# A change to a kernel

A Trainium2 kernel in raw Bass for eight cores. Each change is traced through the code before it is run; then its result is given, and at the end why.

## The inputs

From the reference program:

~~~python
kernel_name = 'mk_adj_resnorm_d1_adj_r2_12a254'
_drawn_inputs = setup_inputs
def setup_inputs(seed: int=0):
    np.random.seed(seed)
    _w = jnp.asarray
    def _rec_inputs():
        import jax
        import jax.numpy as jnp
        _gk = jax.random.key(seed)
        x = 7.22e-05 + 1 * jax.random.normal(jax.random.fold_in(_gk, 1), (4096, 512), jnp.float32)
        _a = jax.random.bernoulli(jax.random.fold_in(_gk, 2), 0.00195312, (4096, 4096))
        _a = jnp.logical_or(_a, jnp.swapaxes(_a, -1, -2))
        _a = jnp.logical_or(_a, jnp.eye(4096, dtype=bool))
        _af = _a.astype(jnp.float32)
        adj = _af
        return (x, adj)
    x, adj = _rec_inputs()
    def _L0_gnn_setup():
        import jax, jax.numpy as jnp
        import numpy as np
        N = 4096
        D = 512
        key = jax.random.key(seed)
        ks = jax.random.split(key, 13)
        w_scale = 1.0 / np.sqrt(D)
        inp = {'query': jax.random.normal(ks[0], (N, D), dtype=jnp.float32), 'key': jax.random.normal(ks[1], (N, D), dtype=jnp.float32), 'value': jax.random.normal(ks[2], (N, D), dtype=jnp.float32), 'adj_matrix': jax.random.randint(ks[3], (N, N), 0, 2).astype(jnp.float32), 'Wq': jax.random.normal(ks[4], (D, D), dtype=jnp.float32) * w_scale, 'bq': jax.random.normal(ks[5], (D,), dtype=jnp.float32) * 0.01, 'Wk': jax.random.normal(ks[6], (D, D), dtype=jnp.float32) * w_scale, 'bk': jax.random.normal(ks[7], (D,), dtype=jnp.float32) * 0.01, 'Wv': jax.random.normal(ks[8], (D, D), dtype=jnp.float32) * w_scale, 'bv': jax.random.normal(ks[9], (D,), dtype=jnp.float32) * 0.01, 'Wm': jax.random.normal(ks[10], (D, D), dtype=jnp.float32) * w_scale, 'bm': jax.random.normal(ks[11], (D,), dtype=jnp.float32) * 0.01}
        return inp
    _L0_gnn_all = _L0_gnn_setup()
    _L0_gnn_in = {k: v for k, v in _L0_gnn_all.items() if k in ('key', 'value', 'Wq', 'bq', 'Wk', 'bk', 'Wv', 'bv', 'Wm', 'bm')}
    del _L0_gnn_all
    return {'x': x, 'adj': adj, 'L0_gnn_key': _L0_gnn_in['key'], 'L0_gnn_value': _L0_gnn_in['value'], 'L0_gnn_Wq': _L0_gnn_in['Wq'], 'L0_gnn_bq': _L0_gnn_in['bq'], 'L0_gnn_Wk': _L0_gnn_in['Wk'], 'L0_gnn_bk': _L0_gnn_in['bk'], 'L0_gnn_Wv': _L0_gnn_in['Wv'], 'L0_gnn_bv': _L0_gnn_in['bv'], 'L0_gnn_Wm': _L0_gnn_in['Wm'], 'L0_gnn_bm': _L0_gnn_in['bm']}
def setup_inputs(seed=0):
    import zlib
    import numpy as np
    out = dict(_drawn_inputs(seed))
    spreads = {}
    factors = {'L0_gnn_bq': 64.0, 'L0_gnn_bk': 64.0, 'L0_gnn_bv': 6.107, 'L0_gnn_bm': 5.687}
    for name, (base, spread) in spreads.items():
        noise = np.random.default_rng([zlib.crc32(name.encode()), seed]).standard_normal(out[name].shape)
        drawn = base * np.exp(spread * noise) if base else spread * noise
        out[name] = jnp.asarray(drawn.astype(out[name].dtype))
    for name, factor in factors.items():
        out[name] = (out[name] * factor).astype(out[name].dtype)
    return out
~~~

## The kernel

This version passes the check below.

~~~python
from contextlib import ExitStack
import concourse.bass as bass
from concourse import mybir
ALU = mybir.AluOpType
ACT = mybir.ActivationFunctionType
AX = mybir.AxisListType
F32 = mybir.dt.float32
F32R = mybir.dt.float32r
ADD_PARTITIONS = bass.bass_isa.ReduceOp.add
CORES = 8
P = 128
N = 4096
D = 512
ROWS = N // CORES
G = ROWS // P
C = D // P
W = 512
PIECES = W // P
NB = N // W
KT = N // P
PAIR = 2
PAIRS = KT // PAIR
BLOCK_PAIRS = PIECES // PAIR
SCORE_UNITS = [(PAIR * u, PAIR) for u in range(PAIRS - 1)] + [(KT - 2, 1), (KT - 1, 1)]
VALUE_UNITS = [(0, 1), (1, 1)] + [(PAIR * u, PAIR) for u in range(1, PAIRS)]
VALUE_FIRST = {first: w for w, (first, _) in enumerate(VALUE_UNITS)}
MASK = 1e9
SCALE = 1.0 / float(N) ** 0.5 / MASK
CUT = 1e-5 / MASK
EPS = 1e-5
SLOTS = 3
WM = 2
WV = NB + 1
V0 = WV + 1
ITEMS = V0 + NB
START = 3
ADJ_SLOTS = 2
BANKS = 8
P_RING = 4
MAGS = 2
WARM_FLAT, WARM_UP = 2, 10
TURN_AT, SPREAD_AT = (2, 1), (2, 3)
TURN_BANK, TOP_BANK = 0, 1
WVM_BANKS = (4, 5, 6, 7)
O_BANKS = (0, 2, 3, 4)
WHOLE, HALVES = slice(0, D), (slice(0, D // 2), slice(D // 2, D))
OUT_PARTS = [(0, WHOLE, 7), (1, WHOLE, 1), (2, WHOLE, 6), (3, HALVES[0], 5), (3, HALVES[1], 0)]
STATS, EPS_TUPLE = 6, 3
STAT_WIDTH = 2 * STATS + EPS_TUPLE
EPS_AT = (STATS, STATS, STATS, 2 * STATS)
WVM_SPLITS = {3: 1, 12: 2, 13: 3}
BM_UNIT, X_UNIT = 3, 8
def gnn_attention(nc, xw, x, adj, Wk, Wv, WmT, keyT, value, biases, bm, ident_in, out):
    x_t = x.rearrange("(g p) d -> p g d", p=P)
    out_t = out.rearrange("(g p) d -> p g d", p=P)
    wv_t, wm_t = (w.rearrange("(c p) d -> p c d", p=P) for w in (Wv, WmT))
    value_t = value.rearrange("(b k p) d -> b p k d", k=PIECES, p=P)
    with ExitStack() as ctx:
        def sb(name, shape, dt=F32, where=ctx):
            return where.enter_context(nc.sbuf_tensor(name, [P] + shape, dt))
        def sem(name):
            return ctx.enter_context(nc.semaphore(name))
        bank = ctx.enter_context(nc.psum_tensor("bank", [P, BANKS, W], F32))
        ident = sb("ident", [P])
        ratio, noise = sb("ratio", [P]), sb("noise", [P])
        bias_c = sb("bias_c", [3, C])
        bk_scaled, bq_bk = sb("bk_scaled", [C]), sb("bq_bk", [C])
        bq_bk_sum = sb("bq_bk_sum", [1])
        min_col = sb("min_col", [G])
        rinv = sb("rinv", [G])
        stats, mean_var = sb("stats", [G, STAT_WIDTH]), sb("mean_var", [G, 2])
        minus_half, rs, shift = (sb(n, [G]) for n in ("minus_half", "rs", "shift"))
        raw = [sb(f"raw{k}", [PIECES, W]) for k in range(SLOTS)]
        hi = [sb(f"hi{k}", [PIECES, W], F32R) for k in range(SLOTS)]
        lo = [sb(f"lo{k}", [PIECES, W], F32R) for k in range(SLOTS)]
        mag = sb("mag", [MAGS, PAIR, ROWS])
        with ExitStack() as score_phase:
            qp_h, qp_l = (sb(n, [C, ROWS], F32R, score_phase) for n in ("qp_h", "qp_l"))
            adj_s = sb("adj_s", [ADJ_SLOTS, PIECES, ROWS], F32, score_phase)
            minima = sb("minima", [PAIR, ROWS], F32, score_phase)
            r_rows = sb("r_rows", [ROWS], F32, score_phase)
        o_h, o_l = sb("o_h", [C, ROWS], F32R), sb("o_l", [C, ROWS], F32R)
        wvm_h, wvm_l = sb("wvm_h", [C, D], F32R), sb("wvm_l", [C, D], F32R)
        sums = sb("sums", [PAIR, ROWS])
        bm_row = sb("bm_row", [D])
        with ExitStack() as early:
            wk_s = sb("wk_s", [C, D], F32, early)
            wk_h, wk_l = (sb(n, [C, D], F32R, early) for n in ("wk_h", "wk_l"))
            xw_s = sb("xw_s", [C, ROWS + D], F32, early)
            xt_s, wq_s = xw_s[:, :, 0:ROWS], xw_s[:, :, ROWS:]
            wq_h, wq_l = (sb(n, [C, D], F32R, early) for n in ("wq_h", "wq_l"))
            xt_h, xt_l = (sb(n, [C, ROWS], F32R, early) for n in ("xt_h", "xt_l"))
            q_h, q_l = (sb(n, [C, ROWS], F32R, early) for n in ("q_h", "q_l"))
            q_bk = sb("q_bk", [C, ROWS], F32, early)
        p_h, p_l = sb("p_h", [P_RING, ROWS], F32R), sb("p_l", [P_RING, ROWS], F32R)
        with ExitStack() as before_y:
            wm_h = sb("wm_h", [C, D], F32R, before_y)
        y = sb("y", [G, D])
        wm_l = sb("wm_l", [C, D], F32R)
        vb, vb_rows = sb("vb", [D]), sb("vb_rows", [D])
        row_sum = sums[:, 1]
        t_s = sb("t_s", [KT, ROWS])
        xt0_in, wq0_in = sem("xt0_in"), sem("wq0_in")
        xw_in = [sem(f"xw_in{c}") for c in range(1, C)]
        wk_in = [sem(f"wk_in{c}") for c in range(C)]
        bias_in, bm_in, ident_in_sem, x_in = sem("bias_in"), sem("bm_in"), sem("ident_in"), sem("x_in")
        block_in = [sem(f"block_in{k}") for k in range(SLOTS)]
        adj_in = [sem(f"adj_in{k}") for k in range(ADJ_SLOTS)]
        out_stored, last_stored = sem("out_stored"), sem("last_stored")
        xt_hi, xt_lo = sem("xt_hi"), sem("xt_lo")
        wq_hi, wq_lo = sem("wq_hi"), sem("wq_lo")
        wk_hi, wk_lo = sem("wk_hi"), sem("wk_lo")
        piece_hi, piece_lo = sem("piece_hi"), sem("piece_lo")
        noise_set = sem("noise_set")
        q_done, q_hi, q_lo = sem("q_done"), sem("q_hi"), sem("q_lo")
        qp_done, qp_hi, qp_lo = sem("qp_done"), sem("qp_hi"), sem("qp_lo")
        bias_op, q_bk_done = sem("bias_op"), sem("q_bk_done")
        r_done, seeded = sem("r_done"), sem("seeded")
        scored, weighted = sem("scored"), sem("weighted")
        mag_done, masked = sem("mag_done"), sem("masked")
        min_part, min_turned, min_done = sem("min_part"), sem("min_turned"), sem("min_done")
        min_spread = sem("min_spread")
        wvm_done, wvm_hi, wvm_lo = sem("wvm_done"), sem("wvm_hi"), sem("wvm_lo")
        vb_part = sem("vb_part")
        vb_spread, xb_done = sem("vb_spread"), sem("xb_done")
        shifted, exp_done = sem("shifted"), sem("exp_done")
        ph_done, pl_done, pv_done = sem("ph_done"), sem("pl_done"), sem("pv_done")
        summed, row_sums, rinv_done = sem("summed"), sem("row_sums"), sem("rinv_done")
        own_sums = sem("own_sums")
        o_done, o_hi, o_lo = sem("o_done"), sem("o_hi"), sem("o_lo")
        projected, y_done, stats_done = sem("projected"), sem("y_done"), sem("stats_done")
        var_ready, half_set, eps_set = sem("var_ready"), sem("half_set"), sem("eps_set")
        root_done, shift_ready = sem("root_done"), sem("shift_ready")
        scaled, normed = sem("scaled"), sem("normed")
        block = ctx.enter_context(nc.Block())
        def ring(item):
            return item if item < WM else item - 1
        def parts(item):
            return (wm_h, wm_l) if item == WM else (hi[ring(item) % SLOTS], lo[ring(item) % SLOTS])
        def key_item(b):
            return b if b < WM else b + 1
        def consumed(place):
            if place < NB:
                return scored, PIECES * (place + 1)
            if place == NB:
                return wvm_done, C
            return pv_done, PIECES * (place - NB)
        @block.sync
        def _(sp):
            def load_block(item):
                if item >= SLOTS:
                    sp.wait_ge(piece_lo, BLOCK_PAIRS * (item - SLOTS + 1))
                if item == WM + SLOTS:
                    sp.wait_ge(vb_part, C)
                src = (wm_t if item == WM else keyT[ring(item)] if item < WV else wv_t if item == WV
                       else value_t[item - V0])
                sp.dma_start(raw[item % SLOTS][:], src).then_inc(block_in[item % SLOTS], 16)
            def load_adj(b):
                if b >= ADJ_SLOTS:
                    sp.wait_ge(weighted, BLOCK_PAIRS * (b - ADJ_SLOTS + 1))
                sp.dma_start(adj_s[:, b % ADJ_SLOTS], adj[b]).then_inc(adj_in[b % ADJ_SLOTS], 16)
            sp.dma_start(xt_s[:, 0], xw[0][:, 0:ROWS]).then_inc(xt0_in, 16)
            sp.dma_start(wq_s[:, 0], xw[0][:, ROWS:]).then_inc(wq0_in, 16)
            for c in range(1, C):
                sp.dma_start(xw_s[:, c], xw[c]).then_inc(xw_in[c - 1], 16)
            sp.dma_start(bias_c[:], biases).then_inc(bias_in, 16)
            for c in range(C):
                sp.dma_start(wk_s[:, c], Wk[c * P:(c + 1) * P]).then_inc(wk_in[c], 16)
            for item in range(START):
                load_block(item)
            load_adj(0)
            sp.dma_start(ident[:], ident_in).then_inc(ident_in_sem, 16)
            load_adj(1)
            for item in range(START, 2 * START):
                load_block(item)
            for b in range(NB):
                if b + ADJ_SLOTS < NB:
                    load_adj(b + ADJ_SLOTS)
                load_block(b + 2 * START)
            sp.wait_ge(seeded, PAIRS)
            sp.dma_start(bm_row[0:1], bm).then_inc(bm_in, 16)
            sp.wait_ge(wvm_done, C)
            sp.dma_start(y[:], x_t).then_inc(x_in, 16)
            for item in range(NB + 2 * START, ITEMS):
                load_block(item)
            for g in range(G - 1):
                sp.wait_ge(normed, g + 1)
                sp.dma_start(out_t[:, g], y[:, g]).then_inc(out_stored, 16)
            sp.wait_ge(scaled, 1)
            sp.dma_start(out_t[:, G - 1, HALVES[0]], y[:, G - 1, HALVES[0]]).then_inc(out_stored, 16)
            sp.wait_ge(out_stored, 16 * G)
            sp.wait_ge(last_stored, 16)
        @block.tensor
        def _(pe):
            def times(dst, a, b, start, stop):
                (ah, al), (bh, bl) = a, b
                pe.matmul(dst, ah, bh, start=start, stop=False, skip_group_check=True)
                pe.matmul(dst, ah, bl, start=False, stop=False, skip_group_check=True)
                return pe.matmul(dst, al, bh, start=False, stop=stop, skip_group_check=True)
            def cols(k):
                return slice(k * P, (k + 1) * P)
            ones = nc.const_aps.tensor(1.0, [P, P], F32)
            for _ in range(WARM_FLAT):
                pe.matmul(bank[:, 0, 0:P], ones, ones, start=True, stop=True)
            pe.wait_ge(noise_set, 2)
            for _ in range(WARM_UP):
                pe.matmul(bank[:, 0, 0:P], noise[:], noise[:], start=True, stop=True)
            for c in range(C):
                if c < C - 1:
                    pe.wait_ge(xt_hi, c + 1)
                    for o in range(C):
                        pe.wait_ge(wq_hi, c + 1)
                        pe.matmul(bank[:, 4 + o], wq_h[:, c, cols(o)], xt_h[:, c], start=c == 0, stop=False,
                                  skip_group_check=True)
                    pe.wait_ge(xt_lo, c + 1)
                    for o in range(C):
                        pe.matmul(bank[:, 4 + o], wq_h[:, c, cols(o)], xt_l[:, c], start=False, stop=False,
                                  skip_group_check=True)
                    pe.wait_ge(wq_lo, c + 1)
                    for o in range(C):
                        pe.matmul(bank[:, 4 + o], wq_l[:, c, cols(o)], xt_h[:, c], start=False, stop=False,
                                  skip_group_check=True)
                else:
                    pe.wait_ge(xt_lo, c + 1)
                    pe.wait_ge(wq_lo, c + 1)
                    for o in range(C):
                        times(bank[:, 4 + o], (wq_h[:, c, cols(o)], wq_l[:, c, cols(o)]), (xt_h[:, c], xt_l[:, c]),
                              False, True).then_inc(q_done, 1)
            for o in range(C):
                pe.wait_ge(wk_lo, o + 1)
                pe.wait_ge(q_lo, o + 1)
                for d in range(C):
                    mm = times(bank[:, d], (wk_h[:, o, cols(d)], wk_l[:, o, cols(d)]),
                               (q_h[:, o], q_l[:, o]), o == 0, o == C - 1)
                    if o == C - 1:
                        mm.then_inc(qp_done, 1)
            for kt in range(KT):
                b, piece = divmod(kt, PIECES)
                k_h, k_l = parts(key_item(b))
                if kt % PAIR == 0:
                    pe.wait_ge(seeded, kt // PAIR + 1)
                if kt % PIECES == 0:
                    pe.wait_ge(piece_lo, BLOCK_PAIRS * (key_item(b) + 1))
                for c in range(C):
                    if kt == 0:
                        pe.wait_ge(qp_lo, c + 1)
                    mm = times(bank[:, (kt + 4) % BANKS], (k_h[:, c, cols(piece)], k_l[:, c, cols(piece)]),
                               (qp_h[:, c], qp_l[:, c]), False, c == C - 1)
                mm.then_inc(scored, 1)
            pe.wait_ge(ident_in_sem, 16)
            wv_h, wv_l = parts(WV)
            for i in range(C):
                pe.wait_ge(weighted, PAIRS - 4 + i // PAIR + 1)
                for c in range(C):
                    if i == 0 and c % PAIR == 0:
                        pe.wait_ge(piece_lo, BLOCK_PAIRS * WV + c // PAIR + 1)
                    if (i, c) == TURN_AT:
                        pe.wait_ge(min_part, len(SCORE_UNITS))
                        for g in range(G):
                            mm = pe.transpose(bank[:, TURN_BANK, cols(g)], minima[:, 0, cols(g)], ident[:])
                        mm.then_inc(min_turned, 1)
                    if (i, c) == SPREAD_AT:
                        pe.wait_ge(min_done, 1)
                        for g in range(G):
                            mm = pe.transpose(bank[:, TOP_BANK, cols(g)], min_col[:, g:g + 1].broadcast_to([P, P]),
                                              ident[:])
                        mm.then_inc(min_spread, 1)
                    mm = times(bank[:, WVM_BANKS[i]], (wv_h[:, c, cols(i)], wv_l[:, c, cols(i)]),
                               (wm_h[:, c], wm_l[:, c]), c == 0, c == C - 1)
                mm.then_inc(wvm_done, 1)
            for kt in range(KT):
                j, piece = divmod(kt, PIECES)
                v_h, v_l = parts(V0 + j)
                if kt in VALUE_FIRST:
                    pe.wait_ge(pl_done, VALUE_FIRST[kt] + 1)
                if piece % PAIR == 0:
                    pe.wait_ge(piece_lo, BLOCK_PAIRS * (V0 + j) + piece // PAIR + 1)
                for d in range(C):
                    if kt == 0 and d == C - 1:
                        pe.wait_ge(wvm_lo, 1)
                    mm = times(bank[:, O_BANKS[d]], (v_h[:, piece, cols(d)], v_l[:, piece, cols(d)]),
                               (p_h[:, kt % P_RING], p_l[:, kt % P_RING]), kt == 0, kt == KT - 1)
                    if kt == KT - 1:
                        mm.then_inc(o_done, 1)
                if kt < KT - 1:
                    mm.then_inc(pv_done, 1)
            pe.wait_ge(wvm_lo, C)
            for k, (g, out_cols, to) in enumerate(OUT_PARTS):
                for d in range(C):
                    if k == 0:
                        pe.wait_ge(o_lo, d + 1)
                    mm = times(bank[:, to, out_cols], (o_h[:, d, cols(g)], o_l[:, d, cols(g)]),
                               (wvm_h[:, d, out_cols], wvm_l[:, d, out_cols]), d == 0, d == C - 1)
                mm.then_inc(projected, 1)
        @block.scalar
        def _(act):
            def split_pieces(item, h):
                k = item % SLOTS
                if h == 0:
                    act.wait_ge(block_in[k], 16 * (item // SLOTS + 1))
                    if item > SLOTS:
                        act.wait_ge(*consumed(ring(item) - SLOTS))
                two = slice(PAIR * h, PAIR * (h + 1))
                act.activation(parts(item)[0][:, two], raw[k][:, two], ACT.Copy).then_inc(piece_hi, 1)
            def seed(u):
                if u == 0:
                    act.wait_ge(r_done, 1)
                    act.wait_ge(q_lo, C)
                    act.wait_ge(q_bk_done, C)
                elif u == 2:
                    act.wait_ge(qp_lo, C)
                elif u >= 4:
                    act.wait_ge(weighted, u - 4 + 1)
                first = (PAIR * u + 4) % BANKS
                act.activation(bank[:, first:first + PAIR], r_rows[:].unsqueeze(1).broadcast_to([P, PAIR, ROWS]),
                               ACT.Copy).then_inc(seeded, 1)
            act.wait_ge(xt0_in, 16)
            act.activation(xt_h[:, 0], xt_s[:, 0], ACT.Copy).then_inc(xt_hi, 1)
            for c in range(1, C):
                act.wait_ge(xw_in[c - 1], 16)
                act.activation(xt_h[:, c], xt_s[:, c], ACT.Copy).then_inc(xt_hi, 1)
            def round_wk(o):
                act.wait_ge(wk_in[o], 16)
                act.activation(wk_h[:, o], wk_s[:, o], ACT.Copy).then_inc(wk_hi, 1)
            def round_q(o):
                act.wait_ge(q_done, o + 1)
                act.activation(q_h[:, o], bank[:, 4 + o], ACT.Identity, bias=bias_c[:, 0, o:o + 1]).then_inc(q_hi, 1)
            round_wk(0)
            round_wk(1)
            act.wait_ge(bias_in, 16)
            for o in range(C):
                round_q(o)
            round_wk(2)
            round_wk(3)
            for item in range(WM):
                for h in range(BLOCK_PAIRS):
                    split_pieces(item, h)
            seed(0)
            for d in range(C):
                act.wait_ge(qp_done, d + 1)
                act.activation(qp_h[:, d], bank[:, d], ACT.Copy, scale=SCALE).then_inc(qp_hi, 1)
            seed(1)
            seed(2)
            seed(3)
            for h in range(BLOCK_PAIRS):
                split_pieces(WM, h)
            for i, (kt, count) in enumerate(SCORE_UNITS):
                if i < PAIRS:
                    split_pieces(START + i // BLOCK_PAIRS, i % BLOCK_PAIRS)
                act.wait_ge(weighted, i + 1)
                if i >= MAGS:
                    act.wait_ge(masked, i - MAGS + 1)
                act.activation(mag[:, i % MAGS, 0:count], t_s[:, kt:kt + count], ACT.Abs).then_inc(mag_done, 1)
                if i + 4 < PAIRS:
                    seed(i + 4)
            def exp(w):
                kt, count = VALUE_UNITS[w]
                act.wait_ge(shifted, w + 1)
                act.activation(t_s[:, kt:kt + count], t_s[:, kt:kt + count], ACT.Exp,
                               scale=-MASK).then_inc(exp_done, 1)
            def split_p(w):
                kt, count = VALUE_UNITS[w]
                act.wait_ge(exp_done, w + 1)
                if kt >= P_RING:
                    act.wait_ge(pv_done, kt + count - P_RING)
                ring = slice(kt % P_RING, kt % P_RING + count)
                act.activation(p_h[:, ring], t_s[:, kt:kt + count], ACT.Copy).then_inc(ph_done, 1)
            def split_wvm(i):
                act.wait_ge(wvm_done, i + 1)
                act.activation(wvm_h[:, i], bank[:, WVM_BANKS[i]], ACT.Copy).then_inc(wvm_hi, 1)
            split_wvm(0)
            exp(0)
            split_p(0)
            exp(1)
            split_p(1)
            exp(2)
            for w in range(1, len(VALUE_UNITS)):
                if w > 1:
                    split_p(w)
                if 1 < w < len(VALUE_UNITS) - 1:
                    exp(w + 1)
                if V0 + 1 + (w - 1) // BLOCK_PAIRS < ITEMS:
                    split_pieces(V0 + 1 + (w - 1) // BLOCK_PAIRS, (w - 1) % BLOCK_PAIRS)
                if w in WVM_SPLITS:
                    split_wvm(WVM_SPLITS[w])
            for d in range(C):
                act.wait_ge(o_done, d + 1)
                act.activation(o_h[:, d], bank[:, O_BANKS[d]], ACT.Copy).then_inc(o_hi, 1)
            for g in range(G - 1):
                act.wait_ge(shift_ready, g + 1)
                act.activation(y[:, g], y[:, g], ACT.Identity, bias=shift[:, g:g + 1],
                               scale=rs[:, g:g + 1]).then_inc(normed, 1)
            act.wait_ge(scaled, 2)
            act.dma_start(out_t[:, G - 1, HALVES[1]], y[:, G - 1, HALVES[1]]).then_inc(last_stored, 16)
            act.wait_ge(last_stored, 16)
        @block.gpsimd
        def _(pool):
            pool.wait_ge(wq_lo, C - 1)
            pool.memset(minus_half[:], -0.5).then_inc(half_set, 1)
            pool.wait_ge(q_bk_done, C)
            pool.partition_all_reduce(r_rows[:], q_bk[:, C - 1], P, ADD_PARTITIONS).then_inc(r_done, 1)
            pool.wait_ge(vb_part, C + 1)
            pool.partition_all_reduce(vb_rows[:], vb[:], P, ADD_PARTITIONS).then_inc(vb_spread, 1)
            pool.wait_ge(summed, len(VALUE_UNITS) - 1)
            pool.partition_all_reduce(row_sum, sums[:, 0], P, ADD_PARTITIONS).then_inc(row_sums, 1)
            pool.wait_ge(half_set, 1)
            for g in range(G):
                one = slice(g, g + 1)
                pool.wait_ge(var_ready, g + 1)
                pool.tensor_tensor(rs[:, one], mean_var[:, g, 1:2], minus_half[:, one], ALU.pow).then_inc(root_done, 1)
                if g < G - 1:
                    pool.wait_ge(root_done, g + 1)
                    pool.tensor_scalar(shift[:, one], mean_var[:, g, 0:1], rs[:, one], -1.0, ALU.mult,
                                       ALU.mult).then_inc(shift_ready, 1)
        @block.vector
        def _(dve):
            dve.memset(ratio[:], -0.97).then_inc(noise_set, 1)
            dve.wait_ge(noise_set, 1)
            dve.tensor_tensor_scan(noise[:], ratio[:], ratio[:], 0.37, ALU.mult, ALU.add).then_inc(noise_set, 1)
            def minus_hi(lo_part, whole, hi_part):
                return dve.tensor_tensor(lo_part, whole, hi_part.bitcast(F32), ALU.subtract)
            def split_pieces(item, h):
                k = item % SLOTS
                two = slice(PAIR * h, PAIR * (h + 1))
                dve.wait_ge(piece_hi, BLOCK_PAIRS * item + h + 1)
                hi_part, lo_part = parts(item)
                minus_hi(lo_part[:, two], raw[k][:, two], hi_part[:, two]).then_inc(piece_lo, 1)
            for c in range(C):
                dve.wait_ge(*((wq0_in, 16) if c == 0 else (xw_in[c - 1], 16)))
                dve.tensor_copy(wq_h[:, c], wq_s[:, c]).then_inc(wq_hi, 1)
                dve.wait_ge(xt_hi, c + 1)
                minus_hi(xt_l[:, c], xt_s[:, c], xt_h[:, c]).then_inc(xt_lo, 1)
                dve.wait_ge(wq_hi, c + 1)
                minus_hi(wq_l[:, c], wq_s[:, c], wq_h[:, c]).then_inc(wq_lo, 1)
            dve.wait_ge(bias_in, 16)
            dve.tensor_scalar(bk_scaled[:], bias_c[:, 1], SCALE, None, ALU.mult).then_inc(bias_op, 1)
            dve.wait_ge(bias_op, 1)
            dve.tensor_tensor(bq_bk[:], bias_c[:, 0], bk_scaled[:], ALU.mult).then_inc(bias_op, 1)
            dve.wait_ge(bias_op, 2)
            dve.tensor_reduce(bq_bk_sum[:], bq_bk[:], AX.X, ALU.add).then_inc(bias_op, 1)
            def lower_wk(o):
                dve.wait_ge(wk_hi, o + 1)
                minus_hi(wk_l[:, o], wk_s[:, o], wk_h[:, o]).then_inc(wk_lo, 1)
            def lower_q(o):
                dve.wait_ge(q_hi, o + 1)
                dve.scalar_tensor_tensor(q_l[:, o], bank[:, 4 + o], bias_c[:, 0, o:o + 1], q_h[:, o].bitcast(F32),
                                         ALU.add, ALU.subtract).then_inc(q_lo, 1)
            def add_to_bias_row(o):
                if o == 0:
                    dve.wait_ge(bias_op, 3)
                    dve.tensor_scalar(q_bk[:, 0], bank[:, 4], bk_scaled[:, 0:1], bq_bk_sum[:, 0:1], ALU.mult,
                                      ALU.add).then_inc(q_bk_done, 1)
                else:
                    dve.wait_ge(q_hi, o + 1)
                    dve.wait_ge(q_bk_done, o)
                    dve.scalar_tensor_tensor(q_bk[:, o], bank[:, 4 + o], bk_scaled[:, o:o + 1], q_bk[:, o - 1],
                                             ALU.mult, ALU.add).then_inc(q_bk_done, 1)
            lower_wk(0)
            lower_wk(1)
            lower_q(0)
            lower_q(1)
            for o in range(C):
                add_to_bias_row(o)
            lower_wk(2)
            lower_q(2)
            lower_wk(3)
            lower_q(3)
            split_pieces(0, 0)
            split_pieces(0, 1)
            for d in range(C):
                dve.wait_ge(qp_hi, d + 1)
                dve.scalar_tensor_tensor(qp_l[:, d], bank[:, d], SCALE, qp_h[:, d].bitcast(F32), ALU.mult,
                                         ALU.subtract).then_inc(qp_lo, 1)
            split_pieces(1, 0)
            split_pieces(1, 1)
            def weigh(i):
                kt, count = SCORE_UNITS[i]
                b, piece = divmod(kt, PIECES)
                dve.wait_ge(scored, kt + count)
                if piece == 0:
                    dve.wait_ge(adj_in[b % ADJ_SLOTS], 16 * (b // ADJ_SLOTS + 1))
                first = (kt + 4) % BANKS
                dve.tensor_tensor(t_s[:, kt:kt + count], bank[:, first:first + count],
                                  adj_s[:, b % ADJ_SLOTS, piece:piece + count], ALU.mult).then_inc(weighted, 1)
            def mask(i):
                kt, count = SCORE_UNITS[i]
                dve.wait_ge(mag_done, i + 1)
                dve.scalar_tensor_tensor(t_s[:, kt:kt + count], mag[:, i % MAGS, 0:count], CUT, t_s[:, kt:kt + count],
                                         ALU.is_lt, ALU.subtract).then_inc(masked, 1)
            def minimum(i):
                kt, count = SCORE_UNITS[i]
                half = slice(0, PAIR) if count == PAIR else slice(kt % PAIR, kt % PAIR + 1)
                dve.wait_ge(masked, i + 1)
                if i > 1:
                    dve.wait_ge(min_part, min(i, PAIRS - 1) - 1)
                so_far = t_s[:, 0:PAIR] if i == 1 else minima[:, half]
                dve.tensor_tensor(minima[:, half], so_far, t_s[:, kt:kt + count], ALU.min).then_inc(min_part, 1)
            def add_bias_part(c):
                src = raw[WM % SLOTS][:, c]
                if c == 0:
                    dve.tensor_scalar(vb[:], src, bias_c[:, 2, 0:1], None, ALU.mult).then_inc(vb_part, 1)
                else:
                    dve.wait_ge(vb_part, c)
                    dve.scalar_tensor_tensor(vb[:], src, bias_c[:, 2, c:c + 1], vb[:], ALU.mult,
                                             ALU.add).then_inc(vb_part, 1)
            def split_wvm(i):
                dve.wait_ge(wvm_hi, i + 1)
                minus_hi(wvm_l[:, i], bank[:, WVM_BANKS[i]], wvm_h[:, i]).then_inc(wvm_lo, 1)
            for h in range(BLOCK_PAIRS):
                split_pieces(WM, h)
            add_bias_part(0)
            LAST = len(SCORE_UNITS) - 1
            for i in range(PAIRS - 1):
                weigh(i)
                if 0 < i < C:
                    add_bias_part(i)
                split_pieces(START + i // BLOCK_PAIRS, i % BLOCK_PAIRS)
                if i > 1:
                    minimum(i - 1)
                if i < PAIRS - 2:
                    mask(i)
            weigh(LAST - 1)
            mask(LAST - 2)
            weigh(LAST)
            mask(LAST - 1)
            minimum(LAST - 2)
            minimum(LAST - 1)
            mask(LAST)
            minimum(LAST)
            dve.wait_ge(min_part, LAST)
            dve.tensor_tensor(minima[:, 0], minima[:, 0], minima[:, 1], ALU.min).then_inc(min_part, 1)
            split_wvm(0)
            dve.wait_ge(min_turned, 1)
            dve.tensor_reduce(min_col[:], bank[:, TURN_BANK].rearrange("p (g k) -> p g k", k=P), AX.X,
                              ALU.min).then_inc(min_done, 1)
            def lower(w):
                kt, count = VALUE_UNITS[w]
                if w == 0:
                    dve.wait_ge(min_spread, 1)
                top = bank[:, TOP_BANK].unsqueeze(1).broadcast_to([P, count, ROWS])
                dve.tensor_tensor(t_s[:, kt:kt + count], t_s[:, kt:kt + count], top, ALU.subtract).then_inc(shifted, 1)
            def split_p(w):
                kt, count = VALUE_UNITS[w]
                ring = slice(kt % P_RING, kt % P_RING + count)
                dve.wait_ge(ph_done, w + 1)
                minus_hi(p_l[:, ring], t_s[:, kt:kt + count], p_h[:, ring]).then_inc(pl_done, 1)
            def add_up(w):
                kt, count = VALUE_UNITS[w]
                if w == 2:
                    dve.wait_ge(exp_done, w + 1)
                    dve.tensor_tensor(sums[:], t_s[:, 0:PAIR], t_s[:, kt:kt + count], ALU.add).then_inc(summed, 1)
                elif w > 2:
                    dve.wait_ge(exp_done, w + 1)
                    dve.wait_ge(summed, w - 2)
                    dve.tensor_tensor(sums[:], sums[:], t_s[:, kt:kt + count], ALU.add).then_inc(summed, 1)
            split_pieces(V0, 1)
            lower(0)
            lower(1)
            lower(2)
            split_p(0)
            split_p(1)
            lower(3)
            for w in range(1, len(VALUE_UNITS)):
                if w > 1:
                    split_p(w)
                    if w + 2 < len(VALUE_UNITS):
                        lower(w + 2)
                    add_up(w)
                if V0 + 1 + (w - 1) // BLOCK_PAIRS < ITEMS:
                    split_pieces(V0 + 1 + (w - 1) // BLOCK_PAIRS, (w - 1) % BLOCK_PAIRS)
                if w in WVM_SPLITS:
                    split_wvm(WVM_SPLITS[w])
                if w == BM_UNIT:
                    dve.wait_ge(bm_in, 16)
                    dve.wait_ge(vb_part, C)
                    dve.tensor_tensor(vb[0:1], vb[0:1], bm_row[0:1], ALU.add).then_inc(vb_part, 1)
                if X_UNIT <= w < X_UNIT + G:
                    g = w - X_UNIT
                    if g == 0:
                        dve.wait_ge(vb_spread, 1)
                        dve.wait_ge(x_in, 16)
                    dve.tensor_tensor(y[:, g], vb_rows[:], y[:, g], ALU.add).then_inc(xb_done, 1)
            dve.memset(stats[:], 0.0).then_inc(eps_set, 1)
            dve.wait_ge(eps_set, 1)
            for g in range(G):
                dve.memset(stats[:, g, EPS_AT[g] + EPS_TUPLE - 1:EPS_AT[g] + EPS_TUPLE], EPS * D).then_inc(eps_set, 1)
            dve.wait_ge(summed, len(VALUE_UNITS) - 2)
            dve.tensor_tensor(sums[:, 0], sums[:, 0], sums[:, 1], ALU.add).then_inc(summed, 1)
            dve.wait_ge(row_sums, 1)
            row_sum_g = row_sum.rearrange("p (g k) -> p g k", k=P)
            dve.tensor_tensor(row_sum_g, row_sum_g, ident[:].unsqueeze(1).broadcast_to([P, G, P]),
                              ALU.mult).then_inc(own_sums, 1)
            dve.wait_ge(own_sums, 1)
            dve.tensor_reduce(rinv[:], row_sum_g, AX.X, ALU.add).then_inc(own_sums, 1)
            dve.wait_ge(own_sums, 2)
            dve.reciprocal(rinv[:], rinv[:]).then_inc(rinv_done, 1)
            for d in range(C):
                dve.wait_ge(o_hi, d + 1)
                minus_hi(o_l[:, d], bank[:, O_BANKS[d]], o_h[:, d]).then_inc(o_lo, 1)
            def residual(k):
                g, c, src = OUT_PARTS[k]
                dve.wait_ge(projected, k + 1)
                dve.scalar_tensor_tensor(y[:, g, c], bank[:, src, c], rinv[:, g:g + 1], y[:, g, c], ALU.mult,
                                         ALU.add).then_inc(y_done, 1)
            def statistics(k):
                g, c, _ = OUT_PARTS[k]
                first = (k - g) * STATS
                dve.wait_ge(y_done, k + 1)
                dve.bn_stats(stats[:, g, first:first + STATS], y[:, g, c]).then_inc(stats_done, 1)
            def moments(g, parts_done):
                dve.wait_ge(stats_done, parts_done)
                dve.bn_aggr(mean_var[:, g], stats[:, g, 0:EPS_AT[g] + EPS_TUPLE]).then_inc(var_ready, 1)
            dve.wait_ge(rinv_done, 1)
            dve.wait_ge(xb_done, G)
            dve.wait_ge(eps_set, 1 + G)
            for g in range(G - 1):
                residual(g)
                statistics(g)
                moments(g, g + 1)
            residual(G - 1)
            statistics(G - 1)
            residual(G)
            statistics(G)
            moments(G - 1, G + 1)
            dve.wait_ge(root_done, G)
            for half in HALVES:
                dve.tensor_scalar(y[:, G - 1, half], y[:, G - 1, half], mean_var[:, G - 1, 0:1], rs[:, G - 1:G],
                                  ALU.subtract, ALU.mult).then_inc(scaled, 1)
def kernel(x, adj, L0_gnn_key, L0_gnn_value, L0_gnn_Wq, L0_gnn_bq, L0_gnn_Wk, L0_gnn_bk,
           L0_gnn_Wv, L0_gnn_bv, L0_gnn_Wm, L0_gnn_bm):
    import concourse.bacc as bacc
    import numpy as np
    from concourse.bass_utils import run_bass_kernel_spmd
    def turned(a):
        a = np.asarray(a).reshape(-1, W, C, P)
        return np.ascontiguousarray(a.transpose(0, 3, 2, 1))
    x, adj = np.asarray(x), np.asarray(adj)
    xT = turned(x).transpose(0, 2, 1, 3)
    WqT = np.asarray(L0_gnn_Wq).T.reshape(C, P, D)
    shared = {
        "Wk": np.ascontiguousarray(L0_gnn_Wk),
        "Wv": np.ascontiguousarray(L0_gnn_Wv), "WmT": np.ascontiguousarray(np.asarray(L0_gnn_Wm).T),
        "keyT": turned(L0_gnn_key), "value": np.ascontiguousarray(L0_gnn_value),
        "biases": np.ascontiguousarray(np.stack([np.asarray(v).reshape(C, P) for v in
                                                 (L0_gnn_bq, L0_gnn_bk, L0_gnn_bv)]).transpose(2, 0, 1)),
        "bm": np.ascontiguousarray(np.asarray(L0_gnn_bm).reshape(1, D)),
        "ident": np.eye(P, dtype=np.float32),
    }
    in_maps = []
    for core in range(CORES):
        rows = slice(core * ROWS, (core + 1) * ROWS)
        own = {
            "xw": np.ascontiguousarray(np.concatenate([xT[core], WqT], axis=2)), "x": np.ascontiguousarray(x[rows]),
            "adj": np.ascontiguousarray(adj[rows].reshape(ROWS, NB, PIECES, P).transpose(1, 3, 2, 0)),
        }
        in_maps.append({f"{n}_in": a for n, a in {**own, **shared}.items()})
    nc = bacc.Bacc("TRN2", target_bir_lowering=False, num_devices=CORES, dynamic_dma_scratch_size=1024)
    args = {n: nc.dram_tensor(f"{n}_in", a.shape, F32, kind="ExternalInput").ap() for n, a in {**own, **shared}.items()}
    out = nc.dram_tensor("out_rows", (ROWS, D), F32, kind="ExternalOutput").ap()
    gnn_attention(nc, args["xw"], args["x"], args["adj"], args["Wk"], args["Wv"], args["WmT"],
                  args["keyT"], args["value"], args["biases"], args["bm"], args["ident"], out)
    results = run_bass_kernel_spmd(nc, in_maps, core_ids=list(range(CORES))).results
    return np.concatenate([r["out_rows"] for r in results])
~~~

## The check

Each version is built for the chip and then run in the instruction-level simulator with its race detector on. The run must end, and the outputs must be finite and agree with the reference within bounds. A version can fail by a data race, a semaphore race, a deadlock, NaN or inf, wrong values, a read of memory that it has not written, or a refusal by the build. The simulator fills memory that was never written with NaN and refuses most reads of bytes that still belong to an earlier tile. The race detector takes semaphore waits and drains, with what follows from them, as order. Queue order serves between TensorE's matmuls and transposes, except in the row-tile case below; on another engine it does not order a compute instruction's write after an earlier compute instruction's read, whatever the distance. It also counts as data races, when nothing orders them, two engines on one PSUM bank and 32-partition quadrant, reads included; two matmuls from different row tiles of one tiling mode into one bank and quadrant; and two Pool instructions in which different Q7 cores both read or both write the same 16 partitions, the cores being counted from each operand's start partition. A wait on an engine's compute instruction covers its earlier compute instructions. Most reads of SBUF or PSUM bytes last written under another tensor's name are refused, padding included.

## Change 1, to the kernel above

~~~diff
--- before.py
+++ after.py
@@ -7,6 +7,7 @@
 F32 = mybir.dt.float32
 F32R = mybir.dt.float32r
 ADD_PARTITIONS = bass.bass_isa.ReduceOp.add
+MAX_PARTITIONS = bass.bass_isa.ReduceOp.max
 CORES = 8
 P = 128
 N = 4096
@@ -39,16 +40,14 @@
 P_RING = 4
 MAGS = 2
 WARM_FLAT, WARM_UP = 2, 10
-TURN_AT, SPREAD_AT = (2, 1), (2, 3)
-TURN_BANK, TOP_BANK = 0, 1
 WVM_BANKS = (4, 5, 6, 7)
-O_BANKS = (0, 2, 3, 4)
+O_BANKS = (0, 1, 2, 3)
 WHOLE, HALVES = slice(0, D), (slice(0, D // 2), slice(D // 2, D))
-OUT_PARTS = [(0, WHOLE, 7), (1, WHOLE, 1), (2, WHOLE, 6), (3, HALVES[0], 5), (3, HALVES[1], 0)]
+OUT_PARTS = [(0, WHOLE, 7), (1, WHOLE, 4), (2, WHOLE, 6), (3, HALVES[0], 5), (3, HALVES[1], 0)]
 STATS, EPS_TUPLE = 6, 3
 STAT_WIDTH = 2 * STATS + EPS_TUPLE
 EPS_AT = (STATS, STATS, STATS, 2 * STATS)
-WVM_SPLITS = {3: 1, 12: 2, 13: 3}
+WVM_SPLITS = {3: 0, 5: 1, 12: 2, 13: 3}
 BM_UNIT, X_UNIT = 3, 8
 def gnn_attention(nc, xw, x, adj, Wk, Wv, WmT, keyT, value, biases, bm, ident_in, out):
     x_t = x.rearrange("(g p) d -> p g d", p=P)
@@ -66,7 +65,6 @@
         bias_c = sb("bias_c", [3, C])
         bk_scaled, bq_bk = sb("bk_scaled", [C]), sb("bq_bk", [C])
         bq_bk_sum = sb("bq_bk_sum", [1])
-        min_col = sb("min_col", [G])
         rinv = sb("rinv", [G])
         stats, mean_var = sb("stats", [G, STAT_WIDTH]), sb("mean_var", [G, 2])
         minus_half, rs, shift = (sb(n, [G]) for n in ("minus_half", "rs", "shift"))
@@ -74,10 +72,11 @@
         hi = [sb(f"hi{k}", [PIECES, W], F32R) for k in range(SLOTS)]
         lo = [sb(f"lo{k}", [PIECES, W], F32R) for k in range(SLOTS)]
         mag = sb("mag", [MAGS, PAIR, ROWS])
+        top_rows = mag[:, 0, 0]
         with ExitStack() as score_phase:
             qp_h, qp_l = (sb(n, [C, ROWS], F32R, score_phase) for n in ("qp_h", "qp_l"))
             adj_s = sb("adj_s", [ADJ_SLOTS, PIECES, ROWS], F32, score_phase)
-            minima = sb("minima", [PAIR, ROWS], F32, score_phase)
+            maxima = sb("maxima", [PAIR, ROWS], F32, score_phase)
             r_rows = sb("r_rows", [ROWS], F32, score_phase)
         o_h, o_l = sb("o_h", [C, ROWS], F32R), sb("o_l", [C, ROWS], F32R)
         wvm_h, wvm_l = sb("wvm_h", [C, D], F32R), sb("wvm_l", [C, D], F32R)
@@ -118,8 +117,7 @@
         r_done, seeded = sem("r_done"), sem("seeded")
         scored, weighted = sem("scored"), sem("weighted")
         mag_done, masked = sem("mag_done"), sem("masked")
-        min_part, min_turned, min_done = sem("min_part"), sem("min_turned"), sem("min_done")
-        min_spread = sem("min_spread")
+        max_part, top_done = sem("max_part"), sem("top_done")
         wvm_done, wvm_hi, wvm_lo = sem("wvm_done"), sem("wvm_hi"), sem("wvm_lo")
         vb_part = sem("vb_part")
         vb_spread, xb_done = sem("vb_spread"), sem("xb_done")
@@ -239,47 +237,47 @@
                 k_h, k_l = parts(key_item(b))
                 if kt % PAIR == 0:
                     pe.wait_ge(seeded, kt // PAIR + 1)
-                if kt % PIECES == 0:
-                    pe.wait_ge(piece_lo, BLOCK_PAIRS * (key_item(b) + 1))
                 for c in range(C):
+                    if piece == 0 and c % PAIR == 0:
+                        pe.wait_ge(piece_lo, BLOCK_PAIRS * key_item(b) + c // PAIR + 1)
                     if kt == 0:
                         pe.wait_ge(qp_lo, c + 1)
                     mm = times(bank[:, (kt + 4) % BANKS], (k_h[:, c, cols(piece)], k_l[:, c, cols(piece)]),
                                (qp_h[:, c], qp_l[:, c]), False, c == C - 1)
                 mm.then_inc(scored, 1)
-            pe.wait_ge(ident_in_sem, 16)
             wv_h, wv_l = parts(WV)
             for i in range(C):
                 pe.wait_ge(weighted, PAIRS - 4 + i // PAIR + 1)
                 for c in range(C):
                     if i == 0 and c % PAIR == 0:
                         pe.wait_ge(piece_lo, BLOCK_PAIRS * WV + c // PAIR + 1)
-                    if (i, c) == TURN_AT:
-                        pe.wait_ge(min_part, len(SCORE_UNITS))
-                        for g in range(G):
-                            mm = pe.transpose(bank[:, TURN_BANK, cols(g)], minima[:, 0, cols(g)], ident[:])
-                        mm.then_inc(min_turned, 1)
-                    if (i, c) == SPREAD_AT:
-                        pe.wait_ge(min_done, 1)
-                        for g in range(G):
-                            mm = pe.transpose(bank[:, TOP_BANK, cols(g)], min_col[:, g:g + 1].broadcast_to([P, P]),
-                                              ident[:])
-                        mm.then_inc(min_spread, 1)
                     mm = times(bank[:, WVM_BANKS[i]], (wv_h[:, c, cols(i)], wv_l[:, c, cols(i)]),
                                (wm_h[:, c], wm_l[:, c]), c == 0, c == C - 1)
                 mm.then_inc(wvm_done, 1)
             for kt in range(KT):
                 j, piece = divmod(kt, PIECES)
                 v_h, v_l = parts(V0 + j)
-                if kt in VALUE_FIRST:
+                if kt > 0 and kt in VALUE_FIRST:
                     pe.wait_ge(pl_done, VALUE_FIRST[kt] + 1)
                 if piece % PAIR == 0:
                     pe.wait_ge(piece_lo, BLOCK_PAIRS * (V0 + j) + piece // PAIR + 1)
+                if kt == 0:
+                    pe.wait_ge(ph_done, 1)
+                    for d in range(C):
+                        pe.matmul(bank[:, O_BANKS[d]], v_h[:, 0, cols(d)], p_h[:, 0], start=True, stop=False,
+                                  skip_group_check=True)
+                    for d in range(C):
+                        pe.matmul(bank[:, O_BANKS[d]], v_l[:, 0, cols(d)], p_h[:, 0], start=False, stop=False,
+                                  skip_group_check=True)
+                    pe.wait_ge(pl_done, 1)
+                    for d in range(C):
+                        mm = pe.matmul(bank[:, O_BANKS[d]], v_h[:, 0, cols(d)], p_l[:, 0], start=False, stop=False,
+                                       skip_group_check=True)
+                    mm.then_inc(pv_done, 1)
+                    continue
                 for d in range(C):
-                    if kt == 0 and d == C - 1:
-                        pe.wait_ge(wvm_lo, 1)
                     mm = times(bank[:, O_BANKS[d]], (v_h[:, piece, cols(d)], v_l[:, piece, cols(d)]),
-                               (p_h[:, kt % P_RING], p_l[:, kt % P_RING]), kt == 0, kt == KT - 1)
+                               (p_h[:, kt % P_RING], p_l[:, kt % P_RING]), False, kt == KT - 1)
                     if kt == KT - 1:
                         mm.then_inc(o_done, 1)
                 if kt < KT - 1:
@@ -357,7 +355,7 @@
                 kt, count = VALUE_UNITS[w]
                 act.wait_ge(shifted, w + 1)
                 act.activation(t_s[:, kt:kt + count], t_s[:, kt:kt + count], ACT.Exp,
-                               scale=-MASK).then_inc(exp_done, 1)
+                               scale=MASK).then_inc(exp_done, 1)
             def split_p(w):
                 kt, count = VALUE_UNITS[w]
                 act.wait_ge(exp_done, w + 1)
@@ -368,7 +366,6 @@
             def split_wvm(i):
                 act.wait_ge(wvm_done, i + 1)
                 act.activation(wvm_h[:, i], bank[:, WVM_BANKS[i]], ACT.Copy).then_inc(wvm_hi, 1)
-            split_wvm(0)
             exp(0)
             split_p(0)
             exp(1)
@@ -395,10 +392,12 @@
             act.wait_ge(last_stored, 16)
         @block.gpsimd
         def _(pool):
-            pool.wait_ge(wq_lo, C - 1)
+            pool.wait_ge(xt_lo, 1)
             pool.memset(minus_half[:], -0.5).then_inc(half_set, 1)
             pool.wait_ge(q_bk_done, C)
             pool.partition_all_reduce(r_rows[:], q_bk[:, C - 1], P, ADD_PARTITIONS).then_inc(r_done, 1)
+            pool.wait_ge(max_part, len(SCORE_UNITS))
+            pool.partition_all_reduce(top_rows, maxima[:, 0], P, MAX_PARTITIONS).then_inc(top_done, 1)
             pool.wait_ge(vb_part, C + 1)
             pool.partition_all_reduce(vb_rows[:], vb[:], P, ADD_PARTITIONS).then_inc(vb_spread, 1)
             pool.wait_ge(summed, len(VALUE_UNITS) - 1)
@@ -486,15 +485,15 @@
                 kt, count = SCORE_UNITS[i]
                 dve.wait_ge(mag_done, i + 1)
                 dve.scalar_tensor_tensor(t_s[:, kt:kt + count], mag[:, i % MAGS, 0:count], CUT, t_s[:, kt:kt + count],
-                                         ALU.is_lt, ALU.subtract).then_inc(masked, 1)
-            def minimum(i):
+                                         ALU.is_lt, ALU.subtract, reverse1=True).then_inc(masked, 1)
+            def maximum(i):
                 kt, count = SCORE_UNITS[i]
                 half = slice(0, PAIR) if count == PAIR else slice(kt % PAIR, kt % PAIR + 1)
                 dve.wait_ge(masked, i + 1)
                 if i > 1:
-                    dve.wait_ge(min_part, min(i, PAIRS - 1) - 1)
-                so_far = t_s[:, 0:PAIR] if i == 1 else minima[:, half]
-                dve.tensor_tensor(minima[:, half], so_far, t_s[:, kt:kt + count], ALU.min).then_inc(min_part, 1)
+                    dve.wait_ge(max_part, min(i, PAIRS - 1) - 1)
+                so_far = t_s[:, 0:PAIR] if i == 1 else maxima[:, half]
+                dve.tensor_tensor(maxima[:, half], so_far, t_s[:, kt:kt + count], ALU.max).then_inc(max_part, 1)
             def add_bias_part(c):
                 src = raw[WM % SLOTS][:, c]
                 if c == 0:
@@ -514,30 +513,27 @@
                 weigh(i)
                 if 0 < i < C:
                     add_bias_part(i)
-                split_pieces(START + i // BLOCK_PAIRS, i % BLOCK_PAIRS)
+                if i < PAIRS - 2:
+                    split_pieces(START + i // BLOCK_PAIRS, i % BLOCK_PAIRS)
                 if i > 1:
-                    minimum(i - 1)
+                    maximum(i - 1)
                 if i < PAIRS - 2:
                     mask(i)
+            mask(LAST - 2)
             weigh(LAST - 1)
-            mask(LAST - 2)
+            maximum(LAST - 2)
             weigh(LAST)
             mask(LAST - 1)
-            minimum(LAST - 2)
-            minimum(LAST - 1)
+            maximum(LAST - 1)
             mask(LAST)
-            minimum(LAST)
-            dve.wait_ge(min_part, LAST)
-            dve.tensor_tensor(minima[:, 0], minima[:, 0], minima[:, 1], ALU.min).then_inc(min_part, 1)
-            split_wvm(0)
-            dve.wait_ge(min_turned, 1)
-            dve.tensor_reduce(min_col[:], bank[:, TURN_BANK].rearrange("p (g k) -> p g k", k=P), AX.X,
-                              ALU.min).then_inc(min_done, 1)
+            maximum(LAST)
+            dve.wait_ge(max_part, LAST)
+            dve.tensor_tensor(maxima[:, 0], maxima[:, 0], maxima[:, 1], ALU.max).then_inc(max_part, 1)
             def lower(w):
                 kt, count = VALUE_UNITS[w]
                 if w == 0:
-                    dve.wait_ge(min_spread, 1)
-                top = bank[:, TOP_BANK].unsqueeze(1).broadcast_to([P, count, ROWS])
+                    dve.wait_ge(top_done, 1)
+                top = top_rows.unsqueeze(1).broadcast_to([P, count, ROWS])
                 dve.tensor_tensor(t_s[:, kt:kt + count], t_s[:, kt:kt + count], top, ALU.subtract).then_inc(shifted, 1)
             def split_p(w):
                 kt, count = VALUE_UNITS[w]
@@ -553,6 +549,7 @@
                     dve.wait_ge(exp_done, w + 1)
                     dve.wait_ge(summed, w - 2)
                     dve.tensor_tensor(sums[:], sums[:], t_s[:, kt:kt + count], ALU.add).then_inc(summed, 1)
+            split_pieces(V0, 0)
             split_pieces(V0, 1)
             lower(0)
             lower(1)
@@ -587,6 +584,7 @@
             dve.wait_ge(summed, len(VALUE_UNITS) - 2)
             dve.tensor_tensor(sums[:, 0], sums[:, 0], sums[:, 1], ALU.add).then_inc(summed, 1)
             dve.wait_ge(row_sums, 1)
+            dve.wait_ge(ident_in_sem, 16)
             row_sum_g = row_sum.rearrange("p (g k) -> p g k", k=P)
             dve.tensor_tensor(row_sum_g, row_sum_g, ident[:].unsqueeze(1).broadcast_to([P, G, P]),
                               ALU.mult).then_inc(own_sums, 1)
~~~

### Trace

1. Hunks in order.
   - `MAX_PARTITIONS` is a new enum name.
   - `TURN_AT`, `SPREAD_AT` and the turn/top banks go.
   - `O_BANKS` becomes 0..3, `OUT_PARTS[1]` uses bank 4, and `WVM_SPLITS` gains `3: 0` and `5: 1`.
   - `min_col` goes, and `top_rows` is `mag[:, 0, 0]`.
   - `minima` is renamed `maxima`. Four semaphores become `max_part` and `top_done`.
   - PE: the key wait is split by c. The ident wait, both transpose groups and the `wvm_lo` wait go. kt 0 of the value product is reordered.
   - ACT: the Exp scale is `MASK`, and the early `split_wvm(0)` goes.
   - Pool: the first wait is `xt_lo`, and a max all-reduce is added.
   - DVE: `reverse1=True`, max for min, a tail reorder, a moved `split_pieces(V0, 0)`, `lower` reads `top_rows`, and an ident wait is added.

2. Sign. The old mask gave `(mag<CUT) - t`, with a minimum and `scale=-MASK`. With operand 1 reversed it gives `t - (mag<CUT)`. A masked entry is then 0 - 1 = -1 and a kept entry is t. `lower` gives t - max, and Exp of 1e9 times that is 1 at the maximum and 0 at masked entries. Both forms give the same weights, and exponents stay at or below 0. Every place where the sign appears (mask, fold, scale) has been changed.

3. Max fold counts. SCORE_UNITS has 17 entries, so LAST=16. `maximum(1)` reads `t_s[:, 0:2]` after `masked` 2 and brings `max_part` to 1. `maximum(7)` waits 6. The loop covers 1..13 at i=2..14. In the tail, 14 waits 13; 15 (kt 30, half 0) waits min(15,15)-1=14; 16 (kt 31, half 1) also waits 14. The final op waits 16 and makes 17, which is the Pool wait `len(SCORE_UNITS)`. Both halves are written before the final op reads them.

4. Can the tail deadlock? DVE order is weigh 14, max 13, mask 14, weigh 15, max 14, weigh 16, mask 15, max 15, mask 16, max 16. Mask 14 needs `mag_done` 15. ACT at i=14 needs `weighted` 15 (already issued), `masked` 13, and item 10's block. That load waits `piece_lo` 2*(10-3+1)=16, met by items 0..7. Mask 15 needs `mag_done` 16, so `weighted` 16 and `masked` 14. Mask 16 needs `weighted` 17 and `masked` 15. Weigh 15 needs `scored` 31, hence seed 15, issued at ACT i=11. Every wait lies behind earlier work.

5. Moved split. DVE splits items 3..9 in i=0..13 and then (10,0) and (10,1), so `piece_lo` stays in item order. Does anything need `piece_lo` 21 before the move's new place? The WV product waits 19 and 20, which item 9 supplies. The load of item 12 waits 20. Only the loads from item 13 on (22 and up) and the value product (from 21) need V0. Nothing that `max_part` depends on needs these. The write of `lo[0]` follows `piece_hi` 21, which ACT gives after `scored` 28, so key block 6 is finished with.

6. Key wait by c. At piece 0, c=0 waits 2*item+1 and c=2 waits 2*item+2. A split half h writes indices 2h and 2h+1 of dim 1, which are exactly the c values used. Pieces 1..3 come after the full wait. For b=2 the item is 3, with waits 7 and 8. Correct.

7. `top_rows` on the bytes of `mag`. Pool writes `mag[:, 0, 0]` after `max_part` 17. The last reader of slot 0 is mask 16; `maximum(16)` waits `masked` 17 and the final max follows. ACT's writes precede through `mag_done`. No later writer of `mag` is printed. The name is still `mag`, so the tensor-name rule holds. DVE reads it after `top_done` 1. Pool's operands are SBUF [128, 512] fp32, starting at partition 0.

8. Storage of `maxima`. The score-phase layout is 16384 for qp, 16384 for adj, 4096 for maxima and 2048 for r_rows. The later layout is 16384 for o, 16384 for wvm, 4096 for `sums`, then `bm_row`. So `sums` lies on `maxima`. Could DVE write `sums` while Pool still reads `maxima`? `add_up(2)` comes after `lower(0)`, which waited `top_done`, so the read is complete. `wvm_h` and `wvm_l` lie on `adj_s`. ACT writes `wvm_h` at w=3, past its wait for `weighted` 17, and DVE writes `wvm_l` after `wvm_hi`. Both are ordered after the last adjacency reads.

9. PSUM. Scores kt 24..27 use banks 4..7 and kt 28..31 use 0..3. WVM in 4 and 5 waits `weighted` 13, which is unit 12 (kt 24, 25). Banks 6 and 7 wait 14, unit 13. Value banks 0..3 were last read by weigh 14..16. The PE wait `ph_done` 1 follows exp 0, `shifted` 1 and therefore all weighs. The removed `wvm_lo` wait protected bank 4 as an output bank, and bank 4 is no longer one. Projection waits `wvm_lo` 4, so ACT and DVE have finished with 4..7. Bank 0, reused for part 4, follows `o_lo` 4, after both engines read it. The Trainium skill (PSUM page) makes conflicts a matter of bank and quadrant, and no pair is left open.

10. Value kt 0. Each bank gets `start=True` once with v_h·p_h, then v_l·p_h, then, after `pl_done` 1, v_h·p_l. Each zero region is its own bank, so interleaving four banks clears nothing of another. Later kt pass start False. `pv_done` rises once for kt 0, and `continue` avoids a second group. kt 1 waits `pl_done` 2 and kt 2 waits 3. The counts match the ring waits.

11. Later splits. ACT does `split_wvm(0)` at w=3 after exp 4, which needs `lower(4)` from DVE w=2. DVE waits `wvm_hi` at w=3. ACT's item 13 at w=5 needs `pv_done` 4. PE can reach it with `pl_done` 3 and `piece_lo` 22, now without any `wvm_lo` wait. Slots 1, 2 and 3 follow at w=5, 12 and 13, and PE needs all four only before projection. No cycle.

12. Pool and ident. `minus_half` overlaps nothing freed, so the earlier memset is safe. The max reduce waits only on scores, before the `vb_part` 5 wait, which DVE supplies at w=3 after `top_done`: no loop. `ident` is now read only by DVE, and `ident_in_sem` 16 is waited just before. No remaining line uses the deleted names.

13. Weighing. The riskiest new access is Pool's write of `top_rows` into live `mag` slot 0, closed by `pool.wait_ge(max_part, len(SCORE_UNITS))`. Next is `sums` over `maxima`, closed by the `top_done` wait in `lower(0)`. What remains is builder behaviour not printed: the `reverse1` keyword and the max reduce op. The forecast is a pass.

Verdict before the run: it passes the check (chance of passing: 88 in 100).

### Result

The version passed the check. It also gave the right result on a Trainium2 chip.

## Why change 1 passed

A near version read memory that it had not written, or went out of bounds:

~~~text
RuntimeError: Attempt to read data for sbuf tensor lo0 (id: 25) accessed memory that's uninitialized
~~~

From that version to this one:

~~~diff
--- before.py
+++ after.py
@@ -238,6 +238,7 @@
                 if kt % PAIR == 0:
                     pe.wait_ge(seeded, kt // PAIR + 1)
-                    pe.wait_ge(piece_lo, BLOCK_PAIRS * key_item(b) + piece // PAIR + 1)
                 for c in range(C):
+                    if piece == 0 and c % PAIR == 0:
+                        pe.wait_ge(piece_lo, BLOCK_PAIRS * key_item(b) + c // PAIR + 1)
                     if kt == 0:
                         pe.wait_ge(qp_lo, c + 1)
@@ -465,9 +466,9 @@
             lower_q(3)
             split_pieces(0, 0)
+            split_pieces(0, 1)
             for d in range(C):
                 dve.wait_ge(qp_hi, d + 1)
                 dve.scalar_tensor_tensor(qp_l[:, d], bank[:, d], SCALE, qp_h[:, d].bitcast(F32), ALU.mult,
                                          ALU.subtract).then_inc(qp_lo, 1)
-            split_pieces(0, 1)
             split_pieces(1, 0)
             split_pieces(1, 1)
~~~

The tightest place is the finer key wait. For keys the second dimension of `lo` is c, so every `kt` reads `k_l[:, c, ...]` for all four c, whereas one `split_pieces(item, h)` fills only c = 2h and 2h+1.

The line that keeps it right is `pe.wait_ge(piece_lo, BLOCK_PAIRS * key_item(b) + c // PAIR + 1)` under `piece == 0 and c % PAIR == 0`. At `kt` 0 it asks for 1 before c=0 and 2 before c=2. Pieces 1 to 3 follow on the same queue.

The near version used `piece // PAIR`, so `kt` 0 passed at `piece_lo` 1 and then read c=2 and c=3. There DVE also ran `split_pieces(0, 1)` only after the loop raising `qp_lo` to 4, while PE read c=2 once `qp_lo` was 3. The message's uninitialized `lo0` fits item 0, slot 0; it names no instruction, but `piece_lo` 1 covers c=0 and c=1, so the unwritten bytes are those of c=2 and c=3, first read at `kt` 0.

The deciding rule comes from code and message: a wait must cover the half indexed by c. Moving `split_pieces(0, 1)` forward alone would cover `kt` 0, because the wait for `qp_lo` 1 then covers that earlier DVE instruction. The wait at `kt` 4 would still ask for 3, while its c=2 needs 4; that combination was not run.

The trace in hindsight. The forecast was right. Step 6 decided it: it matched the c pairs to the halves written, with 7 and 8 for b=2 (item 3), and both recount correctly. The recount also confirms `max_part` 17, `weighted` 13 and 14 for the WVM banks, and `pv_done` 4 for item 13. The pass settles the doubt left in step 13 about `reverse1` and the max all-reduce; the chip run agrees. Step 13 ranked `top_rows` over live `mag` as riskiest; that access is closed by `max_part` 17 and then `top_done`, but no run shown tests it broken. Step 6's place is the one the near version shows failing.

To carry over. When a wait on a split block is made finer, check which index the consumer runs through at that point (c for keys, piece for values) and that the count covers the half holding that index. Check also where the producer's queue issues that half.
